# A change to a kernel

A Trainium2 kernel in Tile for eight cores. Each change is traced through the code before it is run; then its result is given, and at the end why.

## The inputs

From the reference program:

~~~python
kernel_name = 'mk_hybrid_d1_jaxref_r4_895a68'
~~~

The reference program's inputs, by name, type and shape, before any split over the cores:

~~~text
L0_attn_a_x: bfloat16 [2, 2048, 256]
L0_attn_a_wq: bfloat16 [256, 256]
L0_attn_a_wk: bfloat16 [256, 256]
L0_attn_a_wv: bfloat16 [256, 256]
L0_attn_a_wo: bfloat16 [256, 256]
L0_attn_b_Wqk: bfloat16 [256, 512]
L0_attn_b_bqk: bfloat16 [512]
L0_attn_b_Wgate: bfloat16 [256, 16]
L0_attn_b_bgate: bfloat16 [16]
L0_attn_b_Wproj: bfloat16 [256, 256]
L0_attn_b_bproj: bfloat16 [256]
L0_ffn_gate_w: bfloat16 [8, 256]
L0_ffn_w1: bfloat16 [8, 256, 256]
L0_ffn_w2: bfloat16 [8, 256, 256]
~~~

## The kernel

This version passes the check below. Parts that the changes do not touch are left out, as marked.

~~~python
import numpy as np
import ml_dtypes
from concourse import mybir
import concourse.bass as bass
from concourse.replica_groups import (
    CoreAddress,
    get_dma_mask_from_physical,
    logical_to_physical_core_id,
)
F32 = mybir.dt.float32
F16 = mybir.dt.float16
BF = mybir.dt.bfloat16
A = mybir.AluOpType
AF = mybir.ActivationFunctionType
AX = mybir.AxisListType
G8 = [list(range(8))]
NEG = -1e30
WIN = [256, 128, 64, 32, 16, 8]
# ... lines 19 to 26 stand in the diff
for _b in SBANK:
    _s = _o
    for _h in _b:
        SOFF[_h] = _o
        _o += SCOL[_h]
    SLEN.append((_s, _o - _s))
STOT = _o
PBLK = [(0, 2), (0, 1), (0, 0)] + [(h, d) for h in range(1, NH) for d in (1, 0)]
# ... lines 35 to 40 left out
STAGE = 4
# ... lines 42 to 104 left out
def kernel(tc, ins, outs):
    nc = tc.nc
    V, S, PE, GP = nc.vector, nc.scalar, nc.tensor, nc.gpsimd
# ... lines 108 to 123 left out
    with tc.sbuf_pool(name="const", bufs=1) as C, tc.sbuf_pool(name="mp", bufs=1) as MP, \
            tc.psum_pool(name="ps", bufs=1) as Q:
        NB = {"A": 4, "B": 2, "T": 2}
        def ps(tag, shape, dt=F32):
            return Q.tile(shape, dt, name=tag, bufs=NB[tag])
        xin = C.tile([128, 4, 256], BF, name="xin")
        xr = ins["L0_attn_a_x"].rearrange("o (t p) d -> p (o t) d", p=128)
# ... lines 131 to 135 left out
        nc.scalar.dma_start(out=wkv[:, :, 0:256], in_=ins["L0_attn_a_wk"].rearrange("(k p) n -> p k n", p=128))
        nc.sync.dma_start(out=wkv[:, :, 256:512], in_=ins["L0_attn_a_wv"].rearrange("(k p) n -> p k n", p=128))
        wq = C.tile([128, 2, 256], BF, name="wq")
        nc.sync.dma_start(out=wq[:], in_=ins["L0_attn_a_wq"].rearrange("(k p) n -> p k n", p=128))
# ... lines 140 to 144 left out
        nc.sync.dma_start(out=ew[:, 0], in_=ins["L0_ffn_w1"].rearrange("o (k p) n -> p (o k) n", p=128))
        nc.sync.dma_start(out=ew[:, 1], in_=ins["L0_ffn_w2"].rearrange("o (k p) n -> p (o k) n", p=128))
        wo = C.tile([128, 2, 256], BF, name="wo")
        nc.sync.dma_start(out=wo[:], in_=ins["L0_attn_a_wo"].rearrange("(k p) n -> p k n", p=128))
        gw = C.tile([8, 256], BF, name="gw")
        nc.sync.dma_start(out=gw[:], in_=ins["L0_ffn_gate_w"][:, :])
        wqk = C.tile([128, 2, 512], BF, name="wqk")
        nc.sync.dma_start(out=wqk[:], in_=ins["L0_attn_b_Wqk"].rearrange("(k p) n -> p k n", p=128))
        wg = C.tile([128, 2, 16], BF, name="wg")
        nc.sync.dma_start(out=wg[:], in_=ins["L0_attn_b_Wgate"].rearrange("(k p) n -> p k n", p=128))
        wp = C.tile([128, 2, 256], BF, name="wp")
        nc.sync.dma_start(out=wp[:], in_=ins["L0_attn_b_Wproj"].rearrange("(k p) n -> p k n", p=128))
        bqkT = C.tile([128, 4], BF, name="bqkT")
        nc.sync.dma_start(out=bqkT[:], in_=ins["L0_attn_b_bqk"].rearrange("(k p) -> p k", p=128))
        bk_bc = C.tile([128, 96], BF, name="bk_bc")
        nc.sync.dma_start(out=bk_bc[:], in_=ins["L0_attn_b_bqk"][256:352].partition_broadcast(128))
        bg_bc = C.tile([128, 16], BF, name="bg_bc")
# ... lines 162 to 174 stand in the diff
        for tab, til in ((cb, cbt), (cb2, cb2t), (cf, cft)):
            off = 0
            for k in tab:
                K[k] = til[:, off:off + tab[k].shape[1]]
                off += tab[k].shape[1]
        ident = K["ident"]
        expd = K["expd"].rearrange("p (a b) -> p a b", a=5)
        offm = pct[:, 16:32]
        mhalf = C.tile([128, 2], F32, name="mhalf")
        V.memset(mhalf[:], -0.5)
        jk = C.tile([128, 512], BF, name="jk")
        V.memset(jk[:], 0.0)
        wT = C.tile([128, 8, 2, 2, 256], BF, name="wT")
        gT = C.tile([128, 2, 8], BF, name="gT")
        allr = [C.tile([128, 8, 256], BF, name="allr%d" % t) for t in range(4)]
        vaug = C.tile([128, 4, 16, 17], BF, name="vaug")
        GP.memset(vaug[:], 1.0)
        ka = C.tile([128, 4, NH, 17], BF, name="ka")
        send = C.tile([128, 468], BF, name="send")
# ... lines 194 to 200 stand in the diff
        id8 = C.tile([128, 128, 8], BF, name="id8")
        jmask = C.tile([128, JT], F16, name="jmask")
        def warm(n):
            junk = ps("A", [128, 512])
            for _ in range(n):
                PE.matmul(junk[:], lhsT=jk[:, 0:128], rhs=jk[:], start=True, stop=True, skip_group_check=True)
        def consts(k):
            if k == 0:
                for t in range(3):
                    GP.memset(allr[t][:].rearrange("p a b -> p (a b)"), 0.0)
            elif k == 1:
                GP.memset(allr[3][:].rearrange("p a b -> p (a b)"), 0.0)
# ... lines 213 to 224 stand in the diff
                GP.tensor_copy(mS0[:], K["maskS"])
                for h in range(NH):
                    c = SOFF[h]
                    GP.tensor_scalar(mS0[:, c:c + WIN[h] - 1], K["maskS"][:, c:c + WIN[h] - 1], pct[:, 8:9], None, op0=A.add)
                GP.tensor_copy(mS1[:, 127:SCOL[0]], K["maskS"][:, 127:SCOL[0]])
                GP.tensor_scalar(mS1[:, 0:127], K["maskS"][:, 0:127], pct[:, 8:9], None, op0=A.add)
        def evac(i, o, src):
            if i % 2 == 0:
                V.tensor_copy(o, src)
            else:
                S.activation(o, src, AF.Copy)
# ... lines 236 to 239 left out
        MS = {EN.PE, EN.DVE, EN.Activation, EN.Pool}
        class LN:
            def __init__(self, pool, src, order, xT, tag):
                self.P, self.src, self.order, self.xT, self.tag = pool, src, order, xT, tag
                self.mv, self.rs = {}, {}
            def pair(self, q):
                return self.order[2 * q:2 * q + 2]
# ... lines 247 to 251 left out
            def fin(self, q):
# ... lines 253 to 256 left out
                V.tensor_scalar(lv[:], mv[:, :, 1], 1e-5, None, op0=A.add)
                rs = self.P.tile([128, 2], F32, name="rs" + self.tag, bufs=2)
                self.rs[q] = rs
                return GP.tensor_tensor(rs[:], lv[:], mhalf[:], op=A.pow)
# ... lines 261 to 264 left out
            def norm(self, q):
                self.xnorm(q)
                self.xtr(q)
            def xnorm(self, q):
                self.xn = {}
                for i, t in enumerate(self.pair(q)):
                    xn = self.P.tile([128, 256], BF, name="xn" + self.tag, bufs=4)
                    V.tensor_scalar(xn[:], self.src[:, t], self.mv[q][:, i, 0:1], self.rs[q][:, i:i + 1],
                                    op0=A.subtract, op1=A.mult)
                    self.xn[i] = xn
            def xtr(self, q, e=(1, 0)):
                for i, t in enumerate(self.pair(q)):
                    pt = ps("T", [128, 2, 128], BF)
                    for d in range(2):
                        PE.transpose(pt[:, d], self.xn[i][:, d * 128:(d + 1) * 128], ident)
                    evac(e[i], self.xT[:, :, t * 128:(t + 1) * 128], pt[:])
        thr0 = K["thp"][:, 0:1]
        preo = K["thp"][:, 1:1 + ROUNDS]
        class Moe:
            def __init__(self, src, order):
                P = MP
                self.src, self.order = src, order
                self.xT = P.tile([128, 2, 512], BF, name="xTm")
                self.ln = LN(P, src, order, self.xT, "m")
                for n, sh, dt in (("lg", [128, 4, 8], F32), ("ex", [128, 4, 8], F32), ("gg", [128, 4, 8, 8], F32),
                                  ("rk", [128, 4, 8], F32), ("pr", [128, 4, 8], F32), ("sp", [128, 4, 8], F32),
                                  ("k0", [128, 4, 8], F32), ("uns", [128, 4, 8], F32), ("key", [128, 8, 4], F32)):
                    setattr(self, n, P.tile(sh, dt, name=n))
                self.keyt = self.key[:].rearrange("p e t -> p t e")
# ... lines 294 to 320 stand in the diff
                    for fh in range(2):
                        PE.matmul(py[:, t], lhsT=self.hT[:, e, fh, (hf * 2 + t) * 128:(hf * 2 + t + 1) * 128],
                                  rhs=wT[:, e, 1, fh], start=(fh == 0), stop=(fh == 1))
                self.ny += 1
                if self.ny in YD:
                    V.tensor_copy(self.y[:, e, hf * 2:hf * 2 + 2], py[:])
                else:
                    S.activation(self.y[:, e, hf * 2:hf * 2 + 2], py[:], AF.Copy)
            def logits(self, q):
                if self.pl is None:
                    self.pl = ps("B", [128, 4, 8])
                for t in self.ln.pair(q):
                    for d in range(2):
                        PE.matmul(self.pl[:, t], lhsT=self.xT[:, d, t * 128:(t + 1) * 128], rhs=gT[:, d], start=(d == 0), stop=(d == 1),
                                  skip_group_check=True)
            def gate(self):
                P = MP
                lg, ex, pr, gg = self.lg[:], self.ex[:], self.pr[:], self.gg[:]
                mx = P.tile([128, 4], F32, name="mx")
# ... lines 340 to 345 stand in the diff
                V.tensor_tensor(g4, g4, K["tie"].unsqueeze(1).to_broadcast([128, 4, 64]), op=A.is_gt)
                gf = gg.rearrange("p t e j -> p (t e) j")
                V.tensor_reduce(self.rk[:].rearrange("p t e -> p (t e)"), gf, axis=AX.X, op=A.add)
                sm = P.tile([128, 4], F32, name="sm")
                V.tensor_reduce(sm[:], ex, axis=AX.X, op=A.add)
                V.reciprocal(sm[:], sm[:])
                V.tensor_tensor(pr, ex, sm[:].unsqueeze(2).to_broadcast([128, 4, 8]), op=A.mult)
                V.tensor_tensor(gg, gg, pr.unsqueeze(2).to_broadcast([128, 4, 8, 8]), op=A.mult)
                V.scalar_tensor_tensor(self.k0[:], pr, -1.0, self.rk[:], op0=A.add, op1=A.subtract)
# ... lines 355 to 365 stand in the diff
                hT, y = self.hT, self.y
                self.gate()
                rv = P.tile([128, 8, 4], F32, name="rv")
                with tc.collective(replica_groups=G8, shared_outs=[rv[:]], sems=1) as cc:
                    inc = cc.remote_dma_broadcast_einops(rv[:], key[:], remote_sem=cc.sems[0],
                                                         rearrange="R p S t -> S p R t")
                    cc.wait_inc(cc.sems[0], inc, acquire=[rv[:]])
                if self is M1:
                    consts(3)
                self.go(NPRE)
                vals = ps("B", [128, 512])
                rvx = P.tile([128, 4, 8, JT], F32, name="rvx")
                for c4 in range(4):
                    V.tensor_copy(rvx[:, c4], rv[:, :, c4].unsqueeze(2).to_broadcast([128, 8, JT]))
                    PE.matmul(vals[:, c4 * 128:(c4 + 1) * 128], lhsT=rvx[:, c4].rearrange("p r j -> p (r j)"),
# ... lines 381 to 384 left out
                for r in range(ROUNDS):
                    cnt = P.tile([128, 1], F16, name="cnt", bufs=2)
                    V.tensor_scalar(msk[:], vals[:], thr if r == 0 else thr[:], 0.0, op0=A.is_ge, op1=A.add, accum_out=cnt[:])
                    pre = P.tile([128, 1], F32, name="pre", bufs=2)
                    V.tensor_tensor(pre[:], preo[:, r:r + 1], thr if r == 0 else thr[:], op=A.add)
                    self.go(3)
                    pc2 = ps("B", [128, JT])
                    PE.matmul(pc2[:], lhsT=cnt[:].to_broadcast([128, 128]), rhs=jmask[:], start=True, stop=True)
                    ge = P.tile([128, JT], F32, name="ge", bufs=2)
                    idx = P.tile([128, 1], F32, name="idx", bufs=2)
                    V.tensor_scalar(ge[:], pc2[:], CAP, 0.0, op0=A.is_ge, op1=A.add, accum_out=idx[:])
                    thr = P.tile([128, 1], F32, name="thr", bufs=2)
                    V.scalar_tensor_tensor(thr[:], idx[:], step, pre[:], op0=A.mult, op1=A.add)
                    step = step / (JT + 1)
                tsend = P.tile([128, 4], F32, name="tsend")
                V.tensor_copy(tsend[:], thr[:].to_broadcast([128, 4]))
                self.go(32)
                tall = P.tile([128, 8, 4], F32, name="tall")
                with tc.collective(replica_groups=G8, shared_outs=[tall[:]], sems=1) as cc:
                    inc = cc.remote_dma_broadcast_einops(tall[:], tsend[:], remote_sem=cc.sems[0],
                                                         repeat="R p t -> S p R t")
                    cc.wait_inc(cc.sems[0], inc, acquire=[tall[:]])
                dum = P.tile([128, 1], F32, name="dum")
                S.activation(dum[:], hT[:, 7, 1, 0:1], AF.Exp)
                scf = P.tile([128, 4, 8], F32, name="scf")
                sc = P.tile([128, 4, 8], BF, name="sc")
                V.tensor_tensor(scf[:], keyt, tall[:, :, 0].unsqueeze(1).to_broadcast([128, 4, 8]), op=A.is_ge)
                V.tensor_tensor(sc[:], scf[:], pr[:], op=A.mult)
                dgs = {}
                for i in (0, 1, 3, 2):
                    dg = P.tile([128, 128, 8], BF, name="dg%d" % i)
                    (GP if i == 3 else V).tensor_tensor(dg[:], id8[:], sc[:, tord[i]].unsqueeze(1).to_broadcast([128, 128, 8]), op=A.mult)
                    dgs[i] = dg
                for i, t in enumerate(tord):
                    pc = ps("B", [128, 256])
                    for e in range(8):
                        PE.matmul(pc[:], lhsT=dgs[i][:, :, e], rhs=y[:, e, t], start=(e == 0), stop=(e == 7))
                    done(i, t, pc)
        M1 = Moe(x1, (0, 1, 2, 3)) if STAGE >= 2 else None
        with tc.sbuf_pool(name="sa", bufs=1) as P:
            xT = P.tile([128, 2, 512], BF, name="xT")
# ... lines 426 to 437 left out
            bm2 = K["bmask"].unsqueeze(1).to_broadcast([128, 2, 136])
            caus4 = K["causal"].unsqueeze(1).to_broadcast([128, 4, 128])
            nc4 = K["ncaus"].unsqueeze(1).to_broadcast([128, 4, 128])
            pks, pqs, ams, ots, pos, ptos = {}, {}, {}, {}, {}, {}
            ln = LN(P, xin, (0, 1, 2, 3), xT, "a")
            def kvmm(t):
                pk = ps("A", [128, 512])
                for d in range(2):
                    PE.matmul(pk[:], lhsT=xT[:, d, t * 128:(t + 1) * 128], rhs=wkv[:, d], start=(d == 0), stop=(d == 1))
                pks[t] = pk
            kvr = {}
            def kv_act(t):
                src = pks[t][:, 0:256]
                r = P.tile([128, 256], F32, name="fr256", bufs=2)
                S.activation(r[:], src, AF.Relu, scale=-1.0)
                e = P.tile([128, 256], F32, name="fe256", bufs=2)
                S.activation(e[:], r[:], AF.Exp, scale=-1.0)
# ... lines 455 to 459 left out
            def kv_dve(t):
                if t != 1:
                    V.tensor_copy(vaug[:, t, :, 0:16], pks[t][:, 256:512].rearrange("p (h e) -> p h e", h=16))
                V.scalar_tensor_tensor(ktok[:, t], pks[t][:, 0:256], 1.0, kvr[t][:], op0=A.add, op1=A.max)
            def kvouter(dst, t, first, last):
                for hf in range(2):
                    PE.matmul(dst[:, hf], lhsT=ktok[:, t, hf * 128:(hf + 1) * 128],
                              rhs=vaug[:, t, hf * 8:(hf + 1) * 8].rearrange("p h e -> p (h e)"),
                              start=(first and hf == 0), stop=(last and hf == 1), skip_group_check=True)
            def qmm(hf):
                pq = ps("A", [128, 512])
                for d in range(2):
                    PE.matmul(pq[:], lhsT=wq[:, d, hf * 128:(hf + 1) * 128], rhs=xT[:, d], start=(d == 0), stop=(d == 1))
                pqs[hf] = pq
            qes = {}
            def qexp(hf):
                r = P.tile([128, 512], F32, name="fr512", bufs=2)
                S.activation(r[:], pqs[hf][:], AF.Relu, scale=-1.0)
                e = P.tile([128, 512], F32, name="fe512", bufs=2)
                S.activation(e[:], r[:], AF.Exp, scale=-1.0)
                qes[hf] = e
            def qfm(hf):
                V.scalar_tensor_tensor(qT[:, hf], pqs[hf][:], 1.0, qes[hf][:], op0=A.add, op1=A.max)
                qv = qT[:, hf].rearrange("p (c t) -> p c t", c=4)
                V.tensor_scalar(qp[:, hf, :, 0], qv, K["par"][:, 0:1], None, op0=A.mult)
                S.activation(qp[:, hf, :, 1], qv, AF.Copy, scale=K["par"][:, 1:2])
            def ktr():
                ptk = ps("T", [128, 2, 512], BF)
                for hf in range(2):
                    for t in range(4):
                        PE.transpose(ptk[:, hf, t * 128:(t + 1) * 128], ktok[:, t, hf * 128:(hf + 1) * 128], ident)
                for hf in range(2):
                    S.activation(kT[:, hf], ptk[:, hf], AF.Copy)
            cum = ps("B", [128, 2, 136])
            def cumstep(t):
                kvouter(cum, t, t == 0, t == 2)
                V.tensor_tensor(sx[:, t], cum[:], bm2, op=A.mult)
            def prefix():
                V.tensor_tensor(pw[:], allc[:].rearrange("p r f -> p f r"),
                                pct[:, 0:8].unsqueeze(1).to_broadcast([128, 34, 8]), op=A.mult)
                V.tensor_reduce(pref[:], pw[:], axis=AX.X, op=A.add)
                for hf in range(2):
                    V.tensor_tensor(px[:, hf], pref[:, hf * 17:(hf + 1) * 17].unsqueeze(1).to_broadcast([128, 8, 17]),
                                    K["bmask"].rearrange("p (h e) -> p h e", h=8), op=A.mult)
            def scores(c, dv):
                pas = {}
                for g in (1, 3, 2, 0):
                    pas[g] = ps("A", [128, 4, 128])
                    if g not in dv:
                        PE.matmul(pas[g][:], lhsT=ident, rhs=nc4, start=True, stop=False, skip_group_check=True)
                for g in (1, 0, 3, 2):
                    pA, dve = pas[g], g in dv
                    for hf in range(2):
                        PE.matmul(pA[:, 2 * hf:2 * hf + 2].rearrange("p a b -> p (a b)"),
# ... lines 514 to 517 left out
                    if dve:
                        V.tensor_tensor(a[:], pA[:], caus4, op=A.mult)
                    else:
                        S.activation(a[:], pA[:], AF.Relu)
                    ams[c, g] = a
            def numer(c):
                po = ps("B", [128, 272])
                for h in range(16):
                    hf, g, par = h // 8, (h % 8) // 2, h % 2
                    PE.matmul(po[:, h * 17:(h + 1) * 17], lhsT=ams[c, g][:, 2 * hf + par], rhs=vaug[:, c, h],
                              start=(h == 0), stop=False, skip_group_check=True)
                for hf in range(2):
                    o2 = po[:, hf * 136:(hf + 1) * 136]
                    qc = qT[:, hf, c * 128:(c + 1) * 128]
                    if c > 0:
                        PE.matmul(o2, lhsT=qc, rhs=sx[:, c - 1, hf], start=False, stop=False, skip_group_check=True)
                    PE.matmul(o2, lhsT=qc, rhs=px[:, hf].rearrange("p h e -> p (h e)"), start=False, stop=(hf == 1), skip_group_check=True)
                pos[c] = po
            def divide(c):
                po3 = pos[c][:].rearrange("p (h e) -> p h e", h=16)
                den = P.tile([128, 16], F32, name="den", bufs=2)
                V.tensor_scalar(den[:], po3[:, :, 16], 1e-6, None, op0=A.add)
                V.reciprocal(den[:], den[:])
                ot = P.tile([128, 16, 16], BF, name="ot", bufs=2)
                V.tensor_tensor(ot[:], po3[:, :, 0:16], den[:].unsqueeze(2).to_broadcast([128, 16, 16]), op=A.mult)
                ots[c] = ot
            def otr(c):
                otf = ots[c][:].rearrange("p h e -> p (h e)")
                pto = ps("T", [128, 2, 128], BF)
                for hf in range(2):
                    PE.transpose(pto[:, hf], otf[:, hf * 128:(hf + 1) * 128], ident)
# ... lines 549 to 556 stand in the diff
            def wprep(m):
                pt = ps("A", [128, 2, 256], BF)
                for k in range(2):
                    for d in range(2):
                        PE.transpose(pt[:, d, k * 128:(k + 1) * 128], ew[:, m, k, d * 128:(d + 1) * 128], ident)
                V.tensor_copy(mine[:, m], pt[:])
            with tc.manual_schedule(engines=MS):
                warm(11)
                ln.stats(0)
                ln.stats(1)
                consts(0)
                ln.norm(0)
                ln.xnorm(1)
                kvmm(0)
                kvmm(1)
                ln.xtr(1, (0, 0))
# ... lines 573 to 583 left out
                ptot = ps("B", [128, 2, 136])
                for t in range(4):
                    kvouter(ptot, t, t == 0, t == 3)
                    if t < 3:
                        warm(1)
                V.tensor_tensor(tot[:], ptot[:], bm2, op=A.mult)
                V.tensor_reduce(comp[:], tot[:].rearrange("p f (h e) -> p f e h", h=8), axis=AX.X, op=A.add)
                with tc.collective(replica_groups=G8, shared_outs=[allc[:]], sems=1) as cc:
                    inc = cc.remote_dma_broadcast_einops(allc[:], comp[:].rearrange("p a b -> p (a b)"),
                                                         remote_sem=cc.sems[0], repeat="R p f -> S p R f")
# ... lines 594 to 598 left out
                warm(5)
# ... lines 600 to 608 left out
                pg = ps("T", [128, 2, 8], BF)
                for d in range(2):
                    PE.transpose(pg[:, d, :], gw[:, d * 128:(d + 1) * 128], ident[0:8, 0:8])
                V.tensor_copy(gT[:], pg[:])
                with tc.collective(replica_groups=G8, shared_outs=[wT[:]], sems=1) as cc:
                    inc = cc.remote_dma_broadcast_einops(
                        wT[:].rearrange("p r a b c -> p r (a b c)"), mine[:].rearrange("p a b c -> p (a b c)"),
                        remote_sem=cc.sems[0], repeat="R p f -> S p R f")
# ... lines 617 to 624 left out
                owo(0)
                scores(3, (0, 2))
                otr(1)
                numer(2)
                divide(2)
                owo(1)
                if M1:
                    M1.ln.stats(0)
                otr(2)
                numer(3)
# ... lines 635 to 651 stand in the diff
            xT = P.tile([128, 2, 512], BF, name="xT")
            TO = (3, 2, 1, 0)
            lnb = LN(P, x2, TO, xT, "b")
        else:
            TO = (3, 2, 1, 0)
        def done1(i, t, pc):
            if STAGE >= 3 and i == 3:
                lnb.xnorm(0)
            V.tensor_tensor(x2[:, t], x1[:, t], pc[:], op=A.add)
# ... lines 661 to 664 left out
        if STAGE >= 2:
            with tc.manual_schedule(engines=MS):
                M1.run(TO, done1)
        M2 = None
        def attn_b():
            kd = P.tile([128, 512], BF, name="kd")
            q0 = P.tile([128, 512], BF, name="q0")
            qm = P.tile([128, NH, 512], BF, name="qm")
# ... lines 673 to 679 stand in the diff
            p4 = P.tile([128, 4, 4, 10], BF, name="p4")
            pT4 = P.tile([40, 512], BF, name="pT4")
            pr2 = P.tile([128, 5, 512], BF, name="pr2")
            pd = P.tile([128, 5, 512], BF, name="pd")
            gl = P.tile([128, 4, 16], F32, name="gl")
            gm = P.tile([128, 4], F32, name="gm")
            gt = P.tile([128, 4, 16], F32, name="gt")
            nmx = P.tile([128, 4, NH], F32, name="nmx")
            hka = halo[:, 256:460].rearrange("p (k h e) -> p k h e", k=2, h=NH)
            pSs, PTs, obs, oTs, pjs = {}, {}, {}, {}, {}
            def front(half):
                hs = slice(half * 256, half * 256 + 256)
                pk = ps("B", [128, 2, 256])
                for j, c in ((0, 256), (1, 0)):
                    for d in range(2):
                        PE.matmul(pk[:, j], lhsT=wqk[:, d, c:c + 128], rhs=xT[:, d, hs], start=(d == 0), stop=(d == 1))
                S.activation(kd[:, hs], pk[:, 0], AF.Identity, bias=bT[:, 2:3])
                V.tensor_scalar(q0[:, hs], pk[:, 1], bT[:, 0:1], None, op0=A.add)
            def qmask(half):
                hs = slice(half * 256, half * 256 + 256)
                for h in (0, 4, 1, 5, 2, 3):
                    m = K["hmq"][:, h:h + 1]
                    if h == 4:
                        GP.tensor_scalar(qm[:, h, hs], q0[:, hs], m, None, op0=A.mult)
                    elif h == 5:
                        S.activation(qm[:, h, hs], q0[:, hs], AF.Copy, scale=m)
                    else:
                        V.tensor_scalar(qm[:, h, hs], q0[:, hs], m, None, op0=A.mult)
            def back(half):
                hs = slice(half * 256, half * 256 + 256)
                pk = ps("T", [128, 2, 256])
                for j, c in ((0, 384), (1, 128)):
                    for d in range(2):
                        PE.matmul(pk[:, j], lhsT=wqk[:, d, c:c + 128], rhs=xT[:, d, hs], start=(d == 0), stop=(d == 1))
                S.activation(kc[:, 3 + half * 256:259 + half * 256], pk[:, 0], AF.Identity, bias=bT[:, 3:4])
                S.activation(qb[:, hs], pk[:, 1], AF.Identity, bias=bT[:, 1:2])
            def katok(half):
                pkt = ps("T", [128, 2, 96])
                for i in range(2):
                    t = half * 2 + i
                    for d in range(2):
# ... lines 721 to 737 stand in the diff
                    r.append((halo[:, 256 + c0:min(256, 256 + c1)], min(0, c1) - c0))
                if c1 > 0:
                    a0 = max(c0, 0)
                    r.append((kd[:, a0:c1], c1 - a0))
                return r
            def s_mm(t):
                pss = []
                for b, hs in enumerate(SBANK):
                    o0, ln_ = SLEN[b]
                    pS = ps("A", [128, 512])
                    mk = mS0[:, o0:o0 + ln_] if t == 0 else mS1[:] if (t == 1 and b == 0) else K["maskS"][:, o0:o0 + ln_]
                    PE.matmul(pS[:, 0:ln_], lhsT=ident, rhs=mk, start=True, stop=False, skip_group_check=True)
                    for h in hs:
                        c = SOFF[h] - o0
                        for ap, n in kslice(t * 128 - (WIN[h] - 1), t * 128 + 128):
                            PE.matmul(pS[:, c:c + n], lhsT=qm[:, h, t * 128:(t + 1) * 128], rhs=ap,
                                      start=False, stop=(h == hs[-1]), skip_group_check=True)
                            c += n
                    pss.append(pS)
                pSs[t] = pss
# ... lines 758 to 762 left out
            def sexp(t):
                Pb = Pbs[t % 2]
                for b, hs in enumerate(SBANK):
                    for h in hs:
                        c = SOFF[h] - SLEN[b][0]
                        e0 = PEND[h]
                        S.activation(Pb[:, e0 - SCOL[h]:e0], pSs[t][b][:, c:c + SCOL[h]], AF.Exp, bias=nmx[:, t, h:h + 1])
            def ptr(t, ee):
                Pb = Pbs[t % 2]
                PT = P.tile([128, 13, 128], BF, name="PT", bufs=2)
                for b0, n in ((0, 8), (8, 5)):
                    pp = ps("T", [128, 8, 128], BF)
                    for i in range(n):
                        PE.transpose(pp[:, i], Pb[:, (b0 + i) * 128:(b0 + i + 1) * 128], ident)
                    evac(ee[0 if b0 == 0 else 1], PT[:, b0:b0 + n], pp[:, 0:n])
                PTs[t] = PT
            def av(t):
                pav = ps("B" if t > 1 else "A", [128, NH, 17])
                for i, (h, dl) in enumerate(PBLK):
                    kb = t - dl
                    rk = hka[:, kb + 2, h] if kb < 0 else ka[:, kb, h]
                    PE.matmul(pav[:, h], lhsT=PTs[t][:, i], rhs=rk, start=(i == 0), stop=(i == 12), skip_group_check=True)
                dn = P.tile([128, NH], F32, name="dn", bufs=2)
                V.reciprocal(dn[:], pav[:, :, 16])
                V.tensor_tensor(dn[:], dn[:], gt[:, t, 0:NH], op=A.mult)
                ob = P.tile([128, NH, 16], BF, name="ob", bufs=2)
                V.tensor_tensor(ob[:], pav[:, :, 0:16], dn[:].unsqueeze(2).to_broadcast([128, NH, 16]), op=A.mult)
                obs[t] = ob
            def avt(t):
                pot = ps("T", [96, 128], BF)
                PE.transpose(pot[:], obs[t][:].rearrange("p h e -> p (h e)"), ident)
                oT = P.tile([96, 128], BF, name="oTb", bufs=4)
                S.activation(oT[:], pot[:], AF.Copy)
                oTs[t] = oT
            def pj_early(ts):
                pj = ps("B", [128, 2, 256])
                for k, t in enumerate(ts):
                    for i in range(5):
                        PE.matmul(pj[:, k], lhsT=pr2[:, i, t * 128:(t + 1) * 128], rhs=wp[:, 1] if i < 4 else wpX[:],
                                  start=(k == 0 and i == 0), stop=False, skip_group_check=True)
                    pjs[t] = pj[:, k]
            def pj_late(t):
                PE.matmul(pjs[t], lhsT=oTs[t][:], rhs=wp[0:96, 0], start=False, stop=True, skip_group_check=True)
                V.tensor_tensor(x3[:, t], xbp[:, t], pjs[t], op=A.add)
            def gates_mm():
                pgt = ps("B", [128, 4, 16])
                for t in range(4):
                    for d in range(2):
                        PE.matmul(pgt[:, t], lhsT=xT[:, d, t * 128:(t + 1) * 128], rhs=wg[:, d], start=(d == 0), stop=(d == 1))
                V.tensor_tensor(gl[:], pgt[:], bg_bc[:].unsqueeze(1).to_broadcast([128, 4, 16]), op=A.add)
                V.tensor_reduce(gm[:], gl[:], axis=AX.X, op=A.max)
                V.tensor_tensor(gl[:], gl[:], gm[:].unsqueeze(2).to_broadcast([128, 4, 16]), op=A.subtract)
                S.activation(gl[:], gl[:], AF.Exp)
            def gates2():
                V.tensor_reduce(gm[:], gl[:], axis=AX.X, op=A.add)
                V.reciprocal(gm[:], gm[:])
                V.tensor_tensor(gt[:], gl[:], gm[:].unsqueeze(2).to_broadcast([128, 4, 16]), op=A.mult)
# ... lines 820 to 829 stand in the diff
                pS4s.append(pS4)
                first = True
                for t in range(4):
                    for o in range(5):
                        if o < 4:
                            dst = pS4[:, t, o, 2:10]
                        else:
                            dst = pS4[:, t, :, 0:2]
                        PE.matmul(dst, lhsT=pd[:, o, t * 128:(t + 1) * 128], rhs=K["blk8"],
                                  start=first, stop=True, skip_group_check=True)
                        first = False
            def w4_soft1():
                V.tensor_tensor(s4[:].rearrange("p t o h -> p (t o) h"), pS4s[0][:].rearrange("p t o h -> p (t o) h"),
                                offm.unsqueeze(2).to_broadcast([128, 16, 10]), op=A.add)
                V.tensor_reduce(m4[:], s4[:].rearrange("p t o h -> p t h o"), axis=AX.X, op=A.max)
                V.tensor_tensor(s4[:], s4[:], m4[:].unsqueeze(2).to_broadcast([128, 4, 4, 10]), op=A.subtract)
                S.activation(s4[:], s4[:], AF.Exp, scale=0.25)
            def w4_soft2():
                V.tensor_reduce(m4[:], s4[:].rearrange("p t o h -> p t h o"), axis=AX.X, op=A.add)
                V.reciprocal(m4[:], m4[:])
                V.tensor_tensor(m4[:], m4[:], gt[:, :, 6:16], op=A.mult)
                V.tensor_tensor(p4[:], s4[:], m4[:].unsqueeze(2).to_broadcast([128, 4, 4, 10]), op=A.mult)
            def w4_tr():
                pp4 = ps("B", [40, 4, 128], BF)
                for t in range(4):
                    PE.transpose(pp4[:, t], p4[:, t].rearrange("p o h -> p (o h)"), ident)
                V.tensor_copy(pT4[:], pp4[:].rearrange("p t c -> p (t c)"))
            def w4_exp(i):
# ... lines 858 to 864 stand in the diff
                    S.activation(pes[:], pe[:], AF.Copy)
                    GP.tensor_tensor(pr2[:, i], pes[:], kk, op=A.mult)
            def halo_send():
# ... lines 868 to 874 stand in the diff
                        cc.remote_dma(halo[:], send[:], remote_sem=cc.sems[0], **_route(arm, (r + 1) % 8))
                        cc.wait_inc(cc.sems[0], _count(arm, (r - 1) % 8, r), acquire=[halo[:]])
# ... lines 877 to 906 stand in the diff
                    GP.tensor_tensor(xbp[:, t], x2[:, t], bp_bc[:], op=A.add)
# ... lines 908 to 917 stand in the diff
                w4_soft2()
                sexp(0)
                av(2)
                w4_tr()
                ptr(1, (1, 0))
                w4_exp(0)
                w4_exp(1)
                avt(2)
                av(1)
# ... lines 927 to 929 left out
                ptr(0, (1, 0))
# ... lines 931 to 933 left out
                pj_late(2)
                if M2:
                    M2.ln.stats(0)
                av(0)
                pj_early((1, 0))
                avt(0)
                pj_late(1)
# ... lines 941 to 953 stand in the diff
            attn_b()
            SB.__exit__(None, None, None)
        res = C.tile([128, 4, 256], BF, name="res")
        def fin(i, t, pc):
            V.tensor_tensor(res[:, t], x3[:, t], pc[:], op=A.add)
        outv = out.rearrange("b (r t p) d -> t p (b r) d", r=4, p=128)
        def ship():
# ... lines 961 to 973 left out
        if STAGE >= 4:
            with tc.manual_schedule(engines=MS):
                M2.run(TO, fin)
        else:
            for t in range(4):
                V.tensor_copy(res[:, t], [None, x1, x2, x3][STAGE][:, t])
                if STAGE == 1:
                    GP.memset(allr[t][:].rearrange("p a b -> p (a b)"), 0.0)
        ship()
~~~

## The check

Each version is built for the chip and then run in the instruction-level simulator with its race detector on. The run must end, and the outputs must be finite and agree with the reference within bounds. A version can fail by a data race, a semaphore race, a deadlock, NaN or inf, wrong values, a read of memory that it has not written, or a refusal by the build. The simulator fills memory that was never written with NaN and refuses most reads of bytes that still belong to an earlier tile. Tile gives a tile its slot at its first write; tiles of one tag take their slots in the order in which the code first writes them, while other ready work may be reordered; a deadlock over slots is found when the kernel is built.

## Change 1, to the kernel above

~~~diff
--- before.py
+++ after.py
@@ -19,8 +19,8 @@
 NH = 6
 SCOL = [w + 127 for w in WIN]
 SBANK = [[0], [1, 5], [2, 3, 4]]
-NPRE = 8
-YD = (1, 2)
+NPRE = 6
+YD = (1, 3, 5, 7, 9, 11, 13)
 SOFF = {}
 SLEN = []
 _o = 0
@@ -162,13 +162,9 @@
         nc.sync.dma_start(out=bg_bc[:], in_=ins["L0_attn_b_bgate"][:].partition_broadcast(128))
         bp_bc = C.tile([128, 256], BF, name="bp_bc")
         nc.sync.dma_start(out=bp_bc[:], in_=ins["L0_attn_b_bproj"][:].partition_broadcast(128))
-        bqv = ins["L0_attn_b_bqk"].rearrange("(k p) -> p k", p=256)
-        bXb = C.tile([128, 2], BF, name="bXb")
         wpX = C.tile([128, 256], BF, name="wpX")
         for o in range(4):
-            nc.sync.dma_start(out=bXb[32 * o:32 * o + 32], in_=bqv[96:128])
             nc.sync.dma_start(out=wpX[32 * o:32 * o + 32], in_=ins["L0_attn_b_Wproj"][96:128, :])
-        bX = C.tile([128, 2], F32, name="bX")
         cb2t = C.tile([128, cb2_arr.shape[1]], BF, name="cb2t")
         nc.sync.dma_start(out=cb2t[:], in_=cb2_d[:, :])
         K = {}
@@ -194,7 +190,6 @@
         Pbs = [C.tile([128, 1664], BF, name="Pb%d" % i) for i in range(2)]
         mS0 = C.tile([128, STOT], BF, name="mS0")
         mS1 = C.tile([128, SCOL[0]], BF, name="mS1")
-        wX = C.tile([128, 2, 2, 128], BF, name="wX")
         halo = C.tile([128, 468], BF, name="halo")
         xbp = C.tile([128, 4, 256], F32, name="xbp")
         bT = C.tile([128, 5], F32, name="bT")
@@ -213,12 +208,7 @@
                 GP.tensor_copy(id8[:], ident.unsqueeze(2).to_broadcast([128, 128, 8]))
                 GP.memset(ka[:], 1.0)
                 GP.tensor_copy(jmask[:], K["jmask"])
-                GP.tensor_copy(bX[:], bXb[:])
                 GP.tensor_copy(bT[:, 0:4], bqkT[:])
-                for j in range(2):
-                    for d in range(2):
-                        GP.tensor_copy(wX[:, d, j].rearrange("p (a b) -> p a b", a=4),
-                                       wqk[:, d, j * 256 + 96:j * 256 + 128].unsqueeze(1).to_broadcast([128, 4, 32]))
             else:
                 for pb in Pbs:
                     GP.memset(pb[:], 0.0)
@@ -294,27 +284,32 @@
                 self.pl = None
                 self.hT = P.tile([128, 8, 2, 512], BF, name="hT")
                 self.y = P.tile([128, 8, 4, 256], BF, name="y")
-                units = []
-                for hf in (order[0] // 2, order[2] // 2):
-                    u = [(self.l1, 0), (self.l1, 1)]
-                    for e in range(8):
-                        u.append((self.l2, e))
-                        if e + 2 < 8:
-                            u.append((self.l1, e + 2))
-                    units += [(f, e, hf) for f, e in u]
-                self.units = units
+                ha, hb = order[0] // 2, order[2] // 2
+                self.ha = ha
+                a1 = [(self.l1, e, ha) for e in (6, 7)]
+                a2 = [(self.l2, e, ha) for e in range(8)]
+                b1 = [(self.l1, e, hb) for e in range(8)]
+                b2 = [(self.l2, e, hb) for e in range(8)]
+                self.units = [a2[0], a2[1], a1[0], a2[2], a1[1], a2[3], b1[0], a2[4], b1[1], a2[5], b1[2], a2[6], b1[3], a2[7],
+                              b1[4], b2[0], b1[5], b2[1], b1[6], b2[2], b1[7], b2[3], b2[4], b2[5], b2[6], b2[7]]
                 self.ny = 0
+                self.phs = {}
             def go(self, n):
                 for f, e, hf in self.units[:n]:
                     f(e, hf)
                 self.units = self.units[n:]
-            def l1(self, e, hf):
-                ph = ps("A", [128, 2, 256])
+            def l1mm(self, e, hf, tag):
+                ph = ps(tag, [128, 2, 256])
                 for fh in range(2):
                     for d in range(2):
                         PE.matmul(ph[:, fh], lhsT=wT[:, e, 0, d, fh * 128:(fh + 1) * 128], rhs=self.xT[:, d, hf * 256:(hf + 1) * 256],
                                   start=(d == 0), stop=(d == 1))
-                S.activation(self.hT[:, e, :, hf * 256:(hf + 1) * 256], ph[:], AF.Gelu)
+                self.phs[e] = ph
+            def l1act(self, e, hf):
+                S.activation(self.hT[:, e, :, hf * 256:(hf + 1) * 256], self.phs[e][:], AF.Gelu)
+            def l1(self, e, hf):
+                self.l1mm(e, hf, "A")
+                self.l1act(e, hf)
             def l2(self, e, hf):
                 py = ps("A", [128, 2, 256])
                 for t in range(2):
@@ -340,6 +335,8 @@
                 V.tensor_reduce(mx[:], self.pl[:], axis=AX.X, op=A.max)
                 V.tensor_tensor(lg, self.pl[:], mx[:].unsqueeze(2).to_broadcast([128, 4, 8]), op=A.subtract)
                 S.activation(ex, lg, AF.Exp)
+                for e in range(6):
+                    self.l1act(e, self.ha)
                 V.tensor_tensor(gg, lg.unsqueeze(2).to_broadcast([128, 4, 8, 8]),
                                 lg.unsqueeze(3).to_broadcast([128, 4, 8, 8]), op=A.subtract)
                 g4 = gg.rearrange("p t e j -> p t (e j)")
@@ -355,11 +352,14 @@
                 V.tensor_reduce(self.sp[:].rearrange("p t e -> p (t e)"), gf, axis=AX.X, op=A.add)
                 V.tensor_scalar(self.uns[:], self.sp[:], 0.9, -100.0, op0=A.is_ge, op1=A.mult)
                 V.tensor_tensor(self.keyt, self.k0[:], self.uns[:], op=A.add)
-            def half(self, n):
+            def half(self):
                 self.ln.xnorm(1)
-                self.go(n)
-                self.ln.xtr(1, (1, 0))
+                for e in range(4):
+                    self.l1mm(e, self.ha, "A")
+                self.ln.xtr(1, (0, 0))
                 self.logits(1)
+                for e in range(4, 6):
+                    self.l1mm(e, self.ha, "T")
             def run(self, tord, done):
                 P = MP
                 xT, key, keyt, pr = self.xT, self.key, self.keyt, self.pr
@@ -549,8 +549,8 @@
                 oT = P.tile([128, 2, 128], BF, name="oT", bufs=2)
                 S.activation(oT[:], pto[:], AF.Copy)
                 ptos[c] = oT
-            def owo(c):
-                pw2 = ps("T", [128, 256])
+            def owo(c, tag="T"):
+                pw2 = ps(tag, [128, 256])
                 for hf in range(2):
                     PE.matmul(pw2[:], lhsT=ptos[c][:, hf], rhs=wo[:, hf], start=(hf == 0), stop=(hf == 1))
                 V.tensor_tensor(x1[:, c], xin[:, c], pw2[:], op=A.add)
@@ -635,17 +635,21 @@
                 divide(3)
                 owo(2)
                 if M1:
+                    warm(4)
                     M1.ln.bn(1, 0)
                 otr(3)
                 if M1:
                     M1.ln.xnorm(0)
-                owo(3)
+                    warm(2)
+                owo(3, "A")
                 if M1:
-                    M1.ln.xtr(0)
                     M1.ln.bn(1, 1)
                     M1.ln.fin(1)
+                    warm(1)
+                    M1.ln.xtr(0)
                     M1.logits(0)
-                    M1.half(4)
+                    warm(1)
+                    M1.half()
         if STAGE >= 3:
             SB = tc.sbuf_pool(name="sb", bufs=1)
             P = SB.__enter__()
@@ -673,7 +677,6 @@
             kc = P.tile([128, 515], BF, name="kc")
             qb = P.tile([128, 512], BF, name="qb")
             qx = P.tile([128, 512], BF, name="qx")
-            kxr = P.tile([128, 512], BF, name="kxr")
             k4 = P.tile([128, 515], BF, name="k4")
             s4 = P.tile([128, 4, 4, 10], F32, name="s4")
             m4 = P.tile([128, 4, 10], F32, name="m4")
@@ -721,17 +724,10 @@
                         PE.matmul(pkt[:, i], lhsT=xT[:, d, t * 128:(t + 1) * 128], rhs=wqk[:, d, 256:352], start=(d == 0), stop=(d == 1))
                 V.tensor_tensor(ka[:, half * 2:half * 2 + 2, :, 0:16], pkt[:].rearrange("p t (h e) -> p t h e", h=NH),
                                 bk_bc[:].rearrange("p (h e) -> p h e", h=NH).unsqueeze(1).to_broadcast([128, 2, NH, 16]), op=A.add)
-            def xproj(j):
-                px_ = ps("B", [128, 512])
-                for d in range(2):
-                    PE.matmul(px_[:], lhsT=wX[:, d, j], rhs=xT[:, d], start=(d == 0), stop=(d == 1))
-                if j == 1:
-                    S.activation(kxr[:], px_[:], AF.Identity, bias=bX[:, 1:2])
-                else:
-                    V.tensor_scalar(qx[:], px_[:], bX[:, 0:1], None, op0=A.add)
             def shifts():
                 for o in range(4):
-                    GP.tensor_copy(k4[32 * o:32 * o + 32, o:512], kxr[32 * o:32 * o + 32, 0:512 - o])
+                    V.tensor_copy(k4[32 * o:32 * o + 32, o:512], kd[96:128, 0:512 - o])
+                    V.tensor_copy(qx[32 * o:32 * o + 32, :], q0[96:128, :])
             def kslice(c0, c1):
                 r = []
                 if c0 < 0:
@@ -820,10 +816,10 @@
             def halo_in():
                 V.tensor_copy(kc[:, 0:3], halo[:, 461:464])
                 for o in range(1, 4):
-                    V.tensor_copy(k4[32 * o:32 * o + 32, 0:o], halo[32 * o:32 * o + 32, 468 - o:468])
+                    V.tensor_copy(k4[32 * o:32 * o + 32, 0:o], halo[96:128, 256 - o:256])
             def w4_prod(o):
                 a, b = (qb[:], kc[:, 3 - o:515 - o]) if o < 4 else (qx[:], k4[:, 0:512])
-                (GP if o in (0, 1) else V).tensor_tensor(pd[:, o], a, b, op=A.mult)
+                (GP if o == 0 else V).tensor_tensor(pd[:, o], a, b, op=A.mult)
             pS4s = []
             def w4_score():
                 pS4 = ps("B", [128, 4, 4, 10])
@@ -858,7 +854,7 @@
                 pe = ps("A", [128, 512])
                 PE.matmul(pe[:], lhsT=expd[0:40, i], rhs=pT4[:], start=True, stop=True)
                 kk = kc[:, 3 - i:515 - i] if i < 4 else k4[:, 0:512]
-                if i % 2 == 0:
+                if i != 0:
                     V.tensor_tensor(pr2[:, i], pe[:], kk, op=A.mult)
                 else:
                     pes = P.tile([128, 512], BF, name="pes", bufs=2)
@@ -868,7 +864,6 @@
                 GP.tensor_copy(send[:, 0:256], kd[:, 256:512])
                 GP.tensor_copy(send[:, 256:460], ka[:, 2:4].rearrange("p a b c -> p (a b c)"))
                 GP.tensor_copy(send[:, 460:464], kc[:, 511:515])
-                GP.tensor_copy(send[:, 464:468], kxr[:, 508:512])
                 with tc.collective(replica_groups=G8, shared_outs=[halo[:]], sems=1, alternate_barrier_sems=True) as cc:
                     for arm in tc.SwitchCoreId([EN.Pool], n=128):
                         r = arm.logical % 8
@@ -877,30 +872,28 @@
             with tc.manual_schedule(engines=MS):
                 lnb.xtr(0)
                 front(1)
+                back(1)
+                katok(1)
+                halo_send()
                 lnb.xnorm(1)
                 qmask(1)
                 warm(2)
                 lnb.xtr(1)
                 front(0)
-                katok(1)
                 s_mm(3)
                 smax(3)
-                back(1)
                 sexp(3)
-                xproj(1)
-                halo_send()
-                qmask(0)
-                s_mm(2)
                 back(0)
                 katok(0)
-                xproj(0)
+                gates_mm()
+                s_mm(2)
                 smax(2)
                 sexp(2)
-                gates_mm()
+                qmask(0)
+                gates2()
+                ptr(3, (1, 1))
+                halo_in()
                 shifts()
-                ptr(3, (1, 1))
-                gates2()
-                halo_in()
                 for o in (0, 1, 2, 3, 4):
                     w4_prod(o)
                 for t in TO:
@@ -908,10 +901,10 @@
                 s_mm(1)
                 smax(1)
                 sexp(1)
+                av(3)
+                ptr(2, (1, 0))
                 w4_score()
-                av(3)
                 w4_soft1()
-                ptr(2, (0, 1))
                 avt(3)
                 s_mm(0)
                 smax(0)
@@ -941,13 +934,15 @@
                 if M2:
                     M2.ln.bn(1, 0)
                     M2.ln.xnorm(0)
+                    warm(2)
                 pj_late(0)
                 if M2:
-                    M2.ln.xtr(0)
                     M2.ln.bn(1, 1)
                     M2.ln.fin(1)
+                    M2.ln.xtr(0)
                     M2.logits(0)
-                    M2.half(4)
+                    warm(1)
+                    M2.half()
         if STAGE >= 3:
             if STAGE >= 4:
                 M2 = Moe(x3, TO)
~~~

### Trace

1. Hunks in order.
 - NPRE becomes 6; YD becomes the odd counts 1 to 13.
 - The loads of `bXb` and the tiles `bXb`, `bX`, `wX` go.
 - `consts(1)` loses its `bX` and `wX` copies.
 - `Moe.__init__` gets a new `units` list, `ha` and `phs`; `l1` splits into `l1mm` (PSUM tag A or T) and `l1act`.
 - `gate` gains six `l1act` calls after the Exp; `half` issues four `l1mm` in A and two in T.
 - `owo` takes a tag; `owo(3, "A")`; `warm` calls are added and `xtr(0)` moves.
 - `kxr` and `xproj` go; `shifts` copies from `kd[96:128]` and `q0[96:128]` on VectorE.
 - `halo_in` reads `halo[96:128, 256 - o:256]`; `w4_prod` and `w4_exp` move work between engines.
 - `halo_send` loses the copy into `send[:, 464:468]`.
 - The `attn_b` order changes, with `halo_send` early; M2's tail mirrors M1's.

2. Unit list. It holds a2 (8), a1 (2), b1 (8), b2 (8), so 26 entries. First trips: `go(6)` runs l2 e0, l2 e1, l1 e6, l2 e2, l1 e7, l2 e3, all for half `ha`. e0 to e3 have their `hT` from `gate`. Middle: a2[6] comes after a1[0], and a2[7] after a1[1]. b1[4] precedes b2[0], and b1[7] precedes b2[3]. Every l2 follows its l1. `self.go(32)` alone exceeds 26, so none is left unissued. `ny` reaches 16, and each count goes to either VectorE or ScalarE. Closed.

3. PSUM slots in `half`. Could the held tiles starve? NB is A 4, B 2, T 2. `l1mm` e0 to e3 take all four A slots. The `xtr(1, (0, 0))` tiles take both T slots and VectorE frees them through `evac`; e4 and e5 then take T. `pl` holds one B slot. The next A tile is `py` in `go(NPRE)`, after `gate` has issued `self.l1act(e, self.ha)` for e 0 to 5 on ScalarE. `gate` itself asks for no PSUM tile. `vals` takes the second B slot, and `pc2` takes the one that `pl` leaves after its two VectorE reads. The next T tile comes after `run`. No cycle. `owo(3, "A")` and `warm` tiles are consumed before e0 needs a slot, since VectorE adds `pw2` and the junk has no reader.

4. Operands of the early `l1mm`. For M1 `ha` = 0, columns 0:256, tiles 0 and 1, which are pair 0. For M2 the order is (3,2,1,0), so `ha` = 1, columns 256:512, tiles 3 and 2, again pair 0. `M1.ln.xtr(0)` and `M2.ln.xtr(0)` precede `half`. Closed.

5. New sources of the extra-head block. Old `wX` for j = 1 repeated `wqk` columns 352:384, with bias `bqv[96:128]` column 1 = bqk 352:384. Now `kd` is columns 256:384 with bias `bT[:, 2:3]`, so partitions 96 to 127 are columns 352:384. `q0[96:128]` is columns 96:128 with bias `bT[:, 0:1]`. Values match. Is a copy from partitions 96:128 to 32o:32o+32 legal? Each operand takes its partitions from dim 0 by its own start address (the Trainium skill, "SBUF — State Buffer"); 32 partitions fit either way. The VectorE page's hang model needs two SBUF tensor inputs in different quadrants, and a copy has only one.

6. Left halo of `k4`. `send[:, 0:256]` is `kd[:, 256:512]`, so `halo[96:128, 256 - o:256]` is the neighbour's last o columns of channels 96 to 127. For o = 1 that is column 255, for o = 3 columns 253:256. It equals the old `468 - o:468`. `shifts` fills columns o:512 and `halo_in` columns 0:o, so all of `k4[:, 0:512]` is written before `w4_prod(4)`.

7. `attn_b` order. `halo_send` reads `kd` 256:512 (front(1)), `ka` 2:4 (katok(1), ones from `consts(1)`) and `kc` 511:515 (back(1) writes 259:515). All precede it. The Pool wait follows the core's own send, so the ring does not close on itself. `s_mm(3)` starts at key 129, `s_mm(2)` at key 1; both follow `front(0)`. `qmask(0)` precedes `s_mm(1)`; `gates2` precedes `av(3)`; `katok(0)` precedes it too. Score banks: 3 of the 4 A slots per t, and `sexp` of one t precedes the next `s_mm`. `pS4` and `pav` share two B slots and each has an issued reader before the next need. Closed.

8. Engine moves. `w4_exp` with i ≠ 0 has VectorE read one PSUM operand, `pe`, and one SBUF operand; that is allowed. GpSimd touches PSUM nowhere: for i = 0 it reads `pes` in SBUF.

9. The removed copy into `send`. Does anything still read those columns? `send = C.tile([128, 468], BF, name="send")` keeps its width. The remaining writes are 0:256, 256:460 and 460:464, that is 464 of 468 columns. The send is unchanged: `cc.remote_dma(halo[:], send[:], ...)` reads all 468. The deleted line was `GP.tensor_copy(send[:, 464:468], kxr[:, 508:512])`. So 4 BF columns, 8 bytes on each of 128 partitions, lose their visible writer.

10. Could another line fill them? The tile creation block memsets `mhalf`, `jk` and `vaug`, not `send`. The printed body of `consts` covers `allr`, `id8`, `ka`, `jmask`, `bT`, `Pbs` and the masks. The printed collectives target `allc`, `wT`, `rv`, `tall` and `halo`. Some left-out lines could hold a memset, but the old four writes tiled 0:468 exactly and needed none. Const pool `bufs=1` gives `send` its own slot, so no older contents stand there.

11. Does the gap reach a result? `halo[:, 464:468]` receives those bytes. `halo_in` reads 461:464 and 253:256, `hka` reads 256:460, `kslice` stops at 256. No arithmetic uses them, so outputs would stay right. The fault is the DMA's read itself: every core, on every schedule, reads bytes never written, which the check counts as a failure.

12. Weighing. The slots, unit order and shifted sources close. One certain fault on the printed lines remains: `send[:]` read with columns 464:468 unwritten, met when `halo_send` runs. The forecast is a failure by an uninitialised read; the residual doubt is an unseen fill of `send`, or a DMA source that is not inspected.

Verdict before the run: it reads memory that it has not written, or goes out of bounds (chance of passing: 25 in 100).

### Result

The version read memory that it had not written, or went out of bounds.

~~~text
concourse.bass_interp.WorkerFailure: Worker process crashed during simulation: 1 (exit code 1), 2 (exit code 1), 3 (exit code 1), 5 (exit code 1), 6 (exit code 1), 7 (exit code 1), 8 (exit code 1)
Worker 1 raised RuntimeError: Attempt to read data for sbuf tensor send_160 (id: 34) accessed memory that's partially uninitialized
(The other workers' errors are in this exception's `raised`, and on stderr.)
~~~

## Trying a fix

Step 9 found this: `send_160` in the message is the tile `send`, and its partially uninitialized part is columns 464:468. Workers 1 to 3 and 5 to 8 are listed as crashed; only worker 1's error is shown. Both tiles should end at 464, the last filled column.

~~~diff
--- before.py
+++ after.py
@@ -187,9 +187,9 @@
         GP.memset(vaug[:], 1.0)
         ka = C.tile([128, 4, NH, 17], BF, name="ka")
-        send = C.tile([128, 468], BF, name="send")
+        send = C.tile([128, 464], BF, name="send")
         Pbs = [C.tile([128, 1664], BF, name="Pb%d" % i) for i in range(2)]
         mS0 = C.tile([128, STOT], BF, name="mS0")
         mS1 = C.tile([128, SCOL[0]], BF, name="mS1")
-        halo = C.tile([128, 468], BF, name="halo")
+        halo = C.tile([128, 464], BF, name="halo")
         xbp = C.tile([128, 4, 256], F32, name="xbp")
         bT = C.tile([128, 5], F32, name="bT")
~~~

The writes 0:256, 256:460 and 460:464 now tile `send` exactly, and `halo` has the same width. The printed reads of `halo` end at 464 or below, and each tile shrinks by 8 bytes per partition. The remaining risks are a left-out line that names column 468 and a later fault in the new order of `attn_b` or in M2, which the crash kept hidden. Neither shows in the printed lines, so a pass is likely. Chance of passing: 86 in 100.

The patched version passed the check.

The pass confirms that filling the whole sent tile removes the refused read, and that no left-out line needed columns 464:468. The patch cures the fault: those columns no longer exist, no order is added, and nothing of the change is given up. Slicing both operands of `cc.remote_dma` to 0:464 would be another place to mend (not tried). The two narrowed widths were not tested apart, and the patched version was not run on a chip.

## Why change 1 failed

The check's rule decides the case: no `cc.remote_dma` may read SBUF memory that was never written, even where nothing uses the bytes. Before the change, the copy from `kxr` filled the end of `send`. By the code a chip would only move stray bytes into `halo`: `halo_in`, `kslice` and `hka` all stay below the dropped columns (not run).

The trace in hindsight. The forecast was right. Steps 9 to 11 decided it. Step 7 contains a false statement: "The Pool wait follows the core's own send". By default `cc.wait_inc` executes nothing; this core's later accesses to the buffer in `acquire=[halo[:]]` wait for the count. The result settles step 10's doubt about left-out lines: none fills the whole gap before the send. It also settles step 12's doubt whether a DMA source is inspected. The pass of the patched version supports the slot count of step 3 and the order of step 7.

To carry over. When a change deletes one of the copies that fill a staging tile, add up the columns still written and compare them with the slice the send reads; if the send reads more than is written, shrink the tile or the slice sent where no receiver uses the missing columns, and fill them where one does.
